# A change to a kernel

A Trainium2 kernel in raw Bass. Each change is traced through the code before it is run; then its result is given, and at the end why.

## The inputs

The reference program's inputs, by name, type and shape:

~~~text
L0_attn_x: float32 [32, 256, 128]
L0_attn_wq: float32 [128, 1024]
L0_attn_wk_down: float32 [128, 64]
L0_attn_wv_down: float32 [128, 64]
L0_attn_wk_up: float32 [32, 128]
L0_attn_wv_up: float32 [32, 128]
L0_attn_wo: float32 [1024, 128]
L0_ffn_switch_w: float32 [128, 8]
L0_ffn_switch_b: float32 [8]
L0_ffn_w1: float32 [8, 128, 512]
L0_ffn_b1: float32 [8, 512]
L0_ffn_w2: float32 [8, 512, 128]
L0_ffn_b2: float32 [8, 128]
L1_attn_w_qkv: float32 [384, 128]
L1_attn_w_out: float32 [128, 128]
L1_attn_b_out: float32 [128]
L1_ffn_w_gate: int32 [384, 128]
L1_ffn_w_up: int32 [384, 128]
L1_ffn_w_down: int32 [128, 384]
L2_attn_ln_gamma: float32 [128]
L2_attn_ln_beta: float32 [128]
L2_attn_W_in: float32 [128, 512]
L2_attn_b_in: float32 [512]
L2_attn_conv_w: float32 [256, 3]
L2_attn_conv_b: float32 [256]
L2_attn_W_delta: float32 [256, 256]
L2_attn_b_delta: float32 [256]
L2_attn_W_out: float32 [256, 128]
L2_attn_b_out: float32 [128]
L2_ffn_W1: float32 [8, 512, 128]
L2_ffn_b1: float32 [8, 512]
L2_ffn_W2: float32 [8, 128, 512]
L2_ffn_b2: float32 [8, 128]
L3_attn_w_in: float32 [256, 128]
L3_attn_b_in: float32 [256]
L3_attn_w_a: float32 [128, 1, 32]
L3_attn_b_a: float32 [128]
L3_attn_w_b: float32 [128, 1, 32]
L3_attn_b_b: float32 [128]
L3_attn_w_out: float32 [128, 256]
L3_attn_b_out: float32 [128]
L3_ffn_wqkv: float32 [2, 128, 1536]
L3_ffn_q_scale: float32 [2, 64]
L3_ffn_k_scale: float32 [2, 64]
L3_ffn_wo: float32 [2, 512, 128]
L3_ffn_ln_g: float32 [2, 128]
L3_ffn_ln_b: float32 [2, 128]
L3_ffn_w1: float32 [2, 128, 682]
L3_ffn_b1: float32 [2, 682]
L3_ffn_w2: float32 [2, 341, 128]
L3_ffn_b2: float32 [2, 128]
~~~

## The kernel

This version passes the check below. Parts that the changes do not touch are left out, as marked.

~~~python
import itertools
from contextlib import ExitStack
from dataclasses import dataclass
import numpy as np
import concourse.bass as bass
from concourse import mybir
F32 = mybir.dt.float32
I32 = mybir.dt.int32
U32 = mybir.dt.uint32
BF16 = mybir.dt.bfloat16
ALU = mybir.AluOpType
ACT = mybir.ActivationFunctionType
AX = mybir.AxisListType
P = 128
B, T = 32, 256
N = B * T
C = 512
ROUNDS = N // (2 * C)
# ... lines 19 to 21 left out
PRIME = 64
HEADS, N_KV, LAT = 8, 2, 32
EXPERTS, FF0 = 8, 512
FT0 = FF0 // P
TOK = N // P
# ... lines 27 to 32 left out
BLK = 32
class Step:
    def __init__(self, sem, by):
        self.sem, self.by, self.base, self.per = sem, by, by * PRIME, 0
        self.inc = (sem, by)
    def at(self, i, n=0):
        first = self.base + (n + 1) * self.by
        return (self.sem, i * (self.per * self.by) + first)
# ... lines 41 to 46 left out
            STEPS[name].base += (name in self.early) * per * STEPS[name].by
    def __exit__(self, *_):
        for name, per in self.per.items():
            STEPS[name].base += self.rounds * per * STEPS[name].by
            STEPS[name].per = 0
STEPS = {}
# ... lines 53 to 59 stand in the diff
    "a4", "g1", "g2", "g3", "g4", "g5", "t_add", "first",
    "spread", "spread_sb", "q_ps", "q_sb", "k_ps", "k_sb", "v_ps", "v_sb", "o_ps", "o_sb",
    "v_mixed", "rawmax", "qt_ps", "qt_sb", "kt_ps", "kt_sb", "ot_ps", "ot_sb",
    "value_ps", "high_ps", "padded", "tapped", "convolved", "value", "gate_ps", "gate", "delta_ps", "tanh", "delta", "b_scan", "swept", "both", "fused", "gelu",
    "kv_ps", "k_exp", "k_relu", "q_exp", "q_relu", "k_phi", "q_phi", "heads_ps", "k_sum", "k_heads", "kv_heads", "num_ps",
    "den_ps", "den", "z_inv",
# ... lines 66 to 69 left out
def cols(i, u, width, parts=2):
    return bass.ds(i * (parts * width) + u * width, width)
def build(nc, a, out):
    ctx = ExitStack()
    with ctx:
# ... lines 75 to 78 left out
        for n in COMPUTE:
            STEPS[n] = Step(ctx.enter_context(nc.semaphore(n)), 1)
        for n in MOVES:
            STEPS[n] = Step(ctx.enter_context(nc.semaphore(n)), 16)
        for n in X_MOVES:
            STEPS[n] = Step(ctx.enter_context(nc.semaphore(n)), 16)
            STEPS[n].base = 0
        for n in POOL_MOVES:
            STEPS[n] = Step(ctx.enter_context(nc.semaphore(n)), 16)
            STEPS[n].base = 0
        m = {
# ... lines 90 to 92 left out
            "ident": keep("ident", [P, P]),
# ... lines 94 to 99 left out
        ps = ctx.enter_context(nc.psum_tensor("banks", [P, 8, C], F32))
# ... lines 101 to 123 left out
def on_chip(nc, mem):
    NUMBER.append(len(NUMBER))
    return lambda name, *shape, dt=F32: mem.enter_context(nc.sbuf_tensor(f"{name}_{NUMBER[-1]}", list(shape), dt))
def carve(area, *shapes):
    views, at = [], 0
# ... lines 129 to 136 left out
    S = STEPS
# ... lines 138 to 140 left out
def bank(ps, n, *shape):
    size = int(np.prod(shape))
    v = ps[:, n, 0:size]
    if len(shape) == 1:
        return v
    names = "abc"[:len(shape)]
    return v.rearrange(f"p ({' '.join(names)}) -> p {' '.join(names)}", **dict(zip(names[1:], shape[1:])))
def start(nc, m, a):
    S = STEPS
    with nc.Block() as block:
# ... lines 151 to 158 left out
        def _(pool):
            pool.memset(m["ident"][:], 0.0).then_inc(S["g1"].sem, 1)
# ... lines 161 to 169 left out
            for qb in range(2):
                pool.affine_select(out=m["causal"][:, qb, :], in_=m["causal"][:, qb, :], compare_op=ALU.is_ge,
                                   fill=NEG, base=qb * P, pattern=[[-1, T]], channel_multiplier=1)
                last = pool.affine_select(out=m["band"][:, qb, :], in_=m["band"][:, qb, :], compare_op=ALU.is_ge,
# ... lines 174 to 182 left out
def layer_norm(nc, ps, m, src, dst, ahead=(), clear=()):
    S, W = STEPS, 4
    R = N // (W * C)
    with ExitStack() as mem:
        buf = on_chip(nc, mem)
# ... lines 188 to 241 left out
def norm_pair(nc, ps, m, src, dst, dst2, gb):
    S, R, W = STEPS, 2 * ROUNDS, 4
    with ExitStack() as mem:
        buf = on_chip(nc, mem)
        rows, rows2 = buf("ln_rows", P, 3, W, P), buf("ln_rows2", P, 3, W, P)
        st, mv = buf("ln_stats", P, 2, 2, W, 6), buf("ln_moments", P, 2, R, W, 2)
        rs, shift = buf("ln_scale", P, 2, R, W), buf("ln_shift", P, R, W)
# ... lines 249 to 252 left out
        with Stage(1, mean=R, squared=R, variance=R, logged=R, deviation=R, centered=R, scaled=R, copied=R, normed=R // 2,
# ... lines 254 to 281 left out
            def _(dve):
                for n in range(R + 4):
                    if n < R:
                        dve.wait_ge(*S["mean"].at(0, n))
                        for t in range(W):
                            last = dve.bn_stats(st[:, 0, n % 2, t], ps[:, n % 3, t * P:(t + 1) * P])
                        last.then_inc(*S["squared"].inc)
                        dve.wait_ge(*S["squared"].at(0, n))
                        for t in range(W):
                            last = dve.bn_aggr(mv[:, 0, n, t], st[:, 0, n % 2, t])
# ... lines 292 to 297 left out
                    if 0 <= n - 2 < R:
                        c = n - 2
                        dve.wait_ge(*S["scaled"].at(0, c))
                        for t in range(W):
                            last = dve.bn_stats(st[:, 1, c % 2, t], rows[:, c % 3, t])
                        last.then_inc(*S["m3"].inc)
                        dve.wait_ge(*S["m3"].at(0, c))
                        for t in range(W):
                            last = dve.bn_aggr(mv[:, 1, c, t], st[:, 1, c % 2, t])
# ... lines 307 to 312 left out
            def _(act):
                act.preload_act_table_set("natural_log_exp_and_others")
                for n in range(R + 6):
# ... lines 316 to 320 left out
                    if 0 <= n - 1 < R:
# ... lines 322 to 326 left out
                        for t in range(W):
                            last = act.activation(rows[:, c % 3, t], ps[:, c % 3, t * P:(t + 1) * P], ACT.Identity,
# ... lines 329 to 346 left out
            def _(pool):
                for c in range(R):
# ... lines 349 to 351 left out
                    for t in range(W):
                        last = pool.tensor_scalar(rows2[:, c % 3, t], rows[:, c % 3, t], mv[:, 1, c, t, 0:1],
# ... lines 354 to 358 left out
def shift_in(pool, dst, src, i, u, width, free, parts=2, first=None):
    S = STEPS
    seqs = width // T
    pool.wait_ge(*free)
    pool.wait_ge(S["first"].sem, PRIME)
    for b in range(seqs):
        at = (i * (parts * width) + u * width if first is None else first) + b * T
        pool.tensor_copy(dst[0:64, b, :], src[0:64, bass.ds(at, T)])
        last = pool.tensor_copy(dst[64:128, b, 1:T], src[64:128, bass.ds(at, T - 1)])
# ... lines 368 to 372 left out
def written_out(rounds, lead, tail, body):
    for i in range(-lead, rounds + tail):
        body(i)
def there(i, n, per, rounds):
    return not isinstance(i, int) or 0 <= i * per + n < rounds * per
def first_layer(nc, ps, m, a):
    with ExitStack() as mem:
        buf = on_chip(nc, mem)
# ... lines 381 to 386 left out
        with ExitStack() as early:
            up_w, bias2 = on_chip(nc, early)("w1b1", P, EXPERTS, FF0 + FT0), on_chip(nc, early)("b2", P, EXPERTS, P)
            late = m["s"][:, N // 2:].rearrange("p (e f) -> p e f", e=EXPERTS)
            with ExitStack() as rows_mem:
                rows = on_chip(nc, rows_mem)("token_rows", P, TOK, P)
# ... lines 392 to 409 left out
def first_norm(nc, ps, m, a, r, w, rows, sorted_x):
    S, R = STEPS, ROUNDS * 2
    with ExitStack() as mem:
        buf = on_chip(nc, mem)
# ... lines 414 to 426 left out
        with Stage(R, mean=1, centered=1, squared=1, variance=1, logged=1, deviation=1, normed=1, turned=1, turned_sb=1,
# ... lines 428 to 430 left out
                pool.tensor_copy(both[:, 0:P], m["ident"][:])
# ... lines 432 to 444 left out
            def _(pe):
                pe.wait_ge(S["g5"].sem, S["g5"].base + 1)
                for c in range(R + 4):
# ... lines 448 to 459 left out
                    if c >= 4:
                        pe.wait_ge(*S["normed"].at(c, -4))
                        pe.wait_ge(*S["v1"].at(c, -6))
                        for k in range(4):
                            b, at = tile_bank(c, k)
                            first = (c - 4) * C + k * P
                            mm = pe.matmul(ps[:, b, at:at + P + EXPERTS], m["xn"][:, first:first + P], both[:],
                                           start=True, stop=True)
                        mm.then_inc(*S["turned"].inc)
            @block.scalar
            def _(act):
                act.preload_act_table_set("natural_log_exp_and_others")
                for c in range(R + 2):
# ... lines 473 to 476 left out
                    if c >= 2:
# ... lines 478 to 482 left out
                        act.activation(sd[:, c % 2], sd[:, c % 2], ACT.Exp, scale=-0.5).then_inc(*S["deviation"].inc)
            @block.vector
            def _(dve):
                for c in range(R + 5):
# ... lines 487 to 491 left out
                    if 5 <= c:
# ... lines 493 to 495 left out
                        dve.wait_ge(*S["turned"].at(n, 0))
                        if n == 0:
                            dve.wait_ge(*early_in)
                        dve.tensor_copy(rows[:, 4 * n:4 * n + 4].rearrange("p (b k) d -> p b k d", b=2), got[:, :, :, 0:P])\
                            .then_inc(*S["turned_sb"].inc)
                        dve.tensor_tensor(r["lg"][:, 4 * n:4 * n + 4].rearrange("p (b k) e -> p b k e", b=2), got[:, :, :, P:],
                                          sb[:].unsqueeze(1).unsqueeze(1).to_broadcast([P, 2, 2, EXPERTS]), ALU.add)\
# ... lines 503 to 509 left out
        with Stage(1, prep=1, prep_sb=1), nc.Block() as block:
# ... lines 511 to 519 left out
            def _(dve):
                low, high, causal = slice(0, 64), slice(64, P), m["causal"]
                dve.tensor_scalar(w["hide"][low, 0], causal[low, 0, 0:P], -1e30, None, ALU.max)
                dve.tensor_scalar(w["hide"][low, 1], causal[low, 1, 64:64 + P], -1e30, None, ALU.max)
                dve.tensor_scalar(w["hide"][high, 0], causal[high, 0, 64:64 + P], -1e30, None, ALU.max)
                dve.tensor_scalar(w["hide"][high, 1], causal[high, 0, 0:P], -1e30, None, ALU.max)
                dve.tensor_copy(w["one"][:], m["ident"][:])
                for c in range(2):
                    dve.tensor_copy(w["wk"][:, c], wkd[:, c * LAT:(c + 1) * LAT].unsqueeze(1).to_broadcast([P, 4, LAT]))
                dve.wait_ge(*S["prep"].at(0, 0))
                dve.tensor_scalar(w["wq"][:].rearrange("p c l -> p (c l)"), ps[:, 0, 0:2 * P], float(P) ** -0.5, None,
                                  ALU.mult)
                dve.tensor_copy(w["wv"][:], bank(ps, 1, 2, P)).then_inc(*S["prep_sb"].inc)
def latent_attention(nc, ps, m, w, first_pair, pairs, move, weights):
    S = STEPS
    W = 3 * P
    with ExitStack() as mem:
        buf = on_chip(nc, mem)
# ... lines 538 to 590 stand in the diff
                                      wide[:, qb, c * P:(c + 1) * P], m["ident"][:])
            mm.then_inc(*S["spread"].inc)
        def pe_project(pe, i, n, w, name):
            for c in range(2):
                mm = pe.matmul(ps[:, 7, c * T:(c + 1) * T], w(c), xf[:, n % 2], start=True, stop=True)
            mm.then_inc(*S[name].inc)
        def pe_out(pe, i, n):
            pe.wait_ge(*S["attended"].at(i, n))
            for c in range(2):
                mm = pe.matmul(ps[:, 7, 0:T], wv[:, c], ot[:, c], start=(c == 0), stop=(c == 1))
            mm.then_inc(*S["o_ps"].inc)
        def pe_v(pe, i, n):
            for tb in range(2):
# ... lines 604 to 642 stand in the diff
                for i in range(-1, pairs + 1):
                    for u in range(2):
                        if here(i, u - 1, 2):
                            pool.wait_ge(*S["rowsum"].at(i, u - 1))
                            pool.wait_ge(*S["spread"].at(i, u - 2))
                            pool.tensor_copy(wide[:].rearrange("p q (h l) -> p (q h) l", l=LAT),
                                             rs[:].rearrange("p q h -> p (q h)").unsqueeze(2)
                                             .to_broadcast([P, 2 * HEADS, LAT])).then_inc(*S["widened"].inc)
                        if here(i, u + 2, 2):
                            at = (i * 2 + 2 * first_pair + u + 2) * T
                            pool.wait_ge(*S["v_ps"].at(i, u))
                            pool.tensor_copy(xf[:, u], m["xn"][:, at:at + T]).then_inc(*S["copied"].inc)
                        if here(i, u, 2):
                            for t in itertools.islice(tiles, TOK // (2 * pairs) - 1):
                                move(pool, t)
                            if here(i, u + 1, 2):
                                pool.wait_ge(*S["q_sb"].at(i, u + 1))
                            move(pool, next(tiles))
                pool.wait_ge(*S["moved0"].at(0, TOK - 1))
            @block.sync
            def _(sp):
                for dst, src in weights:
                    sp.dma_start(dst, src).then_inc(S["loaded"].sem, 16)
                sp.wait_ge(S["loaded"].sem, S["loaded"].base + 16 * len(weights))
# ... lines 667 to 744 stand in the diff
def route(nc, ps, r):
    S = STEPS
    E = EXPERTS
    with ExitStack() as mem:
        buf = on_chip(nc, mem)
        ints = buf("iotas_i", P, E + TOK + TILES + 8, dt=I32)
        nums = buf("iotas", P, E + TOK + TILES + 8)
        rank, starts, tile_no = nums[:, 0:E], nums[:, E:E + TOK], nums[:, E + TOK:]
        before, ones = buf("before", P, P), buf("ones", P, E * TOK)
        mx, oh, ex, big = buf("top", P, TOK), buf("chosen", P, TOK, E), buf("ex", P, TOK, E), buf("first_top", P, TOK)
        cnt, cum, pos = buf("count", P, E, TOK), buf("cum_count", P, E, TOK), buf("pos", P, E, TOK)
        ends, tiles, rows, adj = buf("row_ends", P, E + 1), buf("tile_ends", P, E + 1), buf("rows", P, E), buf("adj", P, E)
# ... lines 757 to 760 left out
        with Stage(1, v1=25, a1=1, m1=1), nc.Block() as block:
# ... lines 762 to 782 left out
            def _(act):
                act.wait_ge(*S["v1"].at(0, 1))
                act.activation(ex[:], lg[:], ACT.Exp).then_inc(*S["a1"].inc)
            @block.vector
            def _(dve):
                dve.wait_ge(S["g5"].sem, S["g5"].base + 2)
                done = S["v1"].inc
                dve.tensor_reduce(mx[:], lg[:], AX.X, ALU.max).then_inc(*done)
# ... lines 791 to 797 left out
                dve.tensor_reduce(big[:], oh[:], AX.X, ALU.max).then_inc(*done)
# ... lines 799 to 802 left out
                dve.tensor_reduce(mx[:], ex[:], AX.X, ALU.add).then_inc(*done)
                dve.wait_ge(*S["v1"].at(0, 5))
                dve.reciprocal(r["prob"][:], mx[:]).then_inc(*done)
                dve.wait_ge(*S["m1"].at(0, 0))
                dve.tensor_copy(cnt[:], bank(ps, 3, TOK, E).rearrange("p k e -> p e k")).then_inc(*done)
# ... lines 808 to 814 left out
                dve.tensor_tensor(rows[:], ends[:, 1:], ends[:, 0:E], ALU.subtract).then_inc(*done)
# ... lines 816 to 848 left out
    S = STEPS
    G, LAG = TILES // 4, 2
    with ExitStack() as mem:
        buf = on_chip(nc, mem)
        xs, xt, ys = buf("rows_in", P, 3, 4, P), buf("rows_turned", P, 2, C), buf("rows_out", P, 2, 4, P)
        w1, w2, hs = buf("w1b1_now", P, 2, FF0 + FT0), buf("w2b2_now", P, 4, FF0 + P), buf("hidden", P, 4, FT0, P)
        with Stage(1, turned=G, copied=G, up=TILES, gated=TILES, act_a=TILES, down=TILES, added=TILES, g1=TILES, g2=TILES,
                   fetched0=G // 3, fetched1=G // 3, fetched2=G // 3, stored0=G // 2, stored1=G // 2), nc.Block() as block:
# ... lines 857 to 928 left out
                    dve.tensor_copy(xt[:, g % 2], ps[:, 0]).then_inc(*S["copied"].inc)
# ... lines 930 to 946 left out
def gate_tokens(nc, ps, m, r, got):
    S, R = STEPS, ROUNDS * 2
    with ExitStack() as mem:
        gate = on_chip(nc, mem)("gate", P, 2, C)
        with Stage(R, silu=1, turned=1, weighed=1, added=1), nc.Block() as block:
            @block.scalar
            def _(act):
                act.preload_act_table_set("silu_and_others")
                for c in range(R):
                    for k in range(4):
                        t = 4 * c + k
                        last = act.activation(got[:, t], got[:, t], ACT.Silu, scale=r["prob"][:, t:t + 1])
# ... lines 959 to 982 left out
def linear_attention(nc, ps, m, weights, ahead):
    S, R = STEPS, 2 * ROUNDS
    KV_AT, Q_AT, HEADS_AT, DEN_AT, OUT_AT = 0, 2, 3, 5, 6
    with ExitStack() as mem:
        buf = on_chip(nc, mem)
        wq, wout, bout = weights
        blocks = buf("blocks", P, P)
# ... lines 990 to 1001 left out
        with Stage(1, kv_ps=R, q_ps=R, k_exp=R, k_relu=R, v_sb=R, q_exp=R, q_relu=R, k_phi=R, q_phi=R, heads_ps=R,
                   k_sum=R, k_heads=R, kv_heads=R, num_ps=R, den_ps=R, den=R, z_inv=R, weighed=R, o_ps=R,
                   o_sb=R), nc.Block() as block:
# ... lines 1005 to 1151 left out
    S, R = STEPS, 2 * ROUNDS
# ... lines 1153 to 1155 left out
        buf = on_chip(nc, mem)
# ... lines 1157 to 1238 left out
def scan_mixer(nc, ps, m, weights):
    S, R = STEPS, 2 * ROUNDS
    IT = INNER // P
    E = T + 1
    with ExitStack() as mem:
        buf = on_chip(nc, mem)
# ... lines 1245 to 1413 left out
    S = STEPS
# ... lines 1415 to 1417 left out
        buf = on_chip(nc, mem)
# ... lines 1419 to 1435 left out
                            sp.wait_ge(S["first"].sem, PRIME)
# ... lines 1437 to 1480 left out
HEAD = 10
def conv_weights(nc, mem, m, area, a):
    buf = on_chip(nc, mem)
    head = carve(area, (HEAD, 2, P))[0]
# ... lines 1485 to 1487 left out
    pairs = [(win, a["L3_attn_w_in"].rearrange("p (q e) -> p q e", q=2)),
             (wout, a["L3_attn_w_out"].rearrange("(q p) h -> p q h", p=P)),
             (bi[:], a["L3_attn_b_in"]), (bo[:], column(a["L3_attn_b_out"]))]
    W = 3 * BLK
# ... lines 1492 to 1504 left out
def conv_mixer(nc, ps, m, weights, ahead):
    S = STEPS
    SEQS, K = 16, T // BLK
    R = B // SEQS
    ZS, OUTS = SEQS, SEQS // 2
    CS = C // (SEQS * K)
    SETS = BLK // CS
    with ExitStack() as mem:
        buf = on_chip(nc, mem)
        head, rest, bi, bt, bo, win, wout = weights
# ... lines 1515 to 1567 left out
                        act.wait_ge(S["first"].sem, PRIME)
# ... lines 1569 to 1615 left out
def local_attention(nc, ps, m, weights, ahead, ffn_weights, after, out):
    S = STEPS
    QW = HEADS * DH
    R = TOK // 4
    with ExitStack() as mem:
        buf = on_chip(nc, mem)
        wqkv, wo, rope, qks = weights
        tab = buf("rope_scaled", P, 2, 4, DH)
        hide, one = buf("hide", P, 2, 2, P, dt=BF16), buf("ident_bf", P, P, dt=BF16)
# ... lines 1625 to 1627 left out
        qt, kt = buf("qt", P, 2, 4, P), buf("kt", P, 2, 4, T)
        va, vm = buf("v_tok", P, 4, QW), buf("v_mixed", P, QW)
        pr, pt = buf("probs", P, 2, HEADS, P), buf("probs_t", P, 2, C)
        nr, nm = buf("minus_raw", P, HEADS), buf("minus_max", P, 2, HEADS)
        sums, rs = buf("row_sums", P, 2, HEADS), buf("inv_sums", P, HEADS)
        o, ot = buf("attended_tok", P, QW), buf("ot", P, 4, P)
# ... lines 1634 to 1643 left out
        def here(i, n, per=4):
            return there(i, n, per, R)
# ... lines 1646 to 1660 left out
        def pe_scores(pe, i, k):
            tb, b0 = k % 2, 2 * (k % 2)
            pe.wait_ge(*S["qt_sb"].at(i, k))
            pe.wait_ge(*S["kt_sb"].at(i, k))
            pe.wait_ge(*S["exps"].at(i, 2 * (k - 2) + 1))
            for par in range(2):
                rows = slice(64 * par, 64 * par + 64)
                for w in range(2):
                    pe.matmul(bank(ps, b0 + par, 4, P)[64 * w:64 * w + 64], one[rows, rows],
                              hide[rows, tb, w:w + 1].to_broadcast([64, 4, P]), start=True, stop=False)
            keys = kt[:, k // 2].rearrange("p c (w t) -> p c w t", t=WINDOW)
            for c in range(4):
                for par in range(2):
                    rows = slice(64 * par, 64 * par + 64)
                    for w in range(2):
                        if tb == 0:
                            near = keys[rows, c, 0:2]
                        else:
                            near = keys[rows, c, 2:4] if w else keys[rows, c, 2:0:-1]
                        mm = pe.matmul(ps[64 * w:64 * w + 64, b0 + par, c * P:(c + 1) * P],
                                       qt[rows, k % 2, c, 64 * w:64 * w + 64], near, start=False, stop=(c == 3))
            mm.then_inc(*S["scores"].inc)
        def pe_turn(pe, i, k, h):
            pe.wait_ge(*S["exps"].at(i, 2 * k + h))
            pe.wait_ge(*S["turned_sb"].at(i, 2 * k + h - 1))
            for n in range(4):
                mm = pe.transpose(ps[:, 4, n * P:(n + 1) * P], pr[:, k % 2, 4 * h + n], m["ident"][:])
            mm.then_inc(*S["turned"].inc)
        def pe_mix(pe, i, k, h):
            tb = k % 2
            pe.wait_ge(*S["turned_sb"].at(i, 2 * k + h))
            if h == 0:
                pe.wait_ge(*S["attended"].at(i, k - 1))
                pe.wait_ge(*S["v_sb"].at(i, k))
                if tb:
                    pe.wait_ge(*S["v_mixed"].at(i, k // 2))
            for n in range(4):
                at = slice((4 * h + n) * DH, (4 * h + n + 1) * DH)
                for w in range(2):
                    mm = pe.matmul(ps[64 * w:64 * w + 64, 5, at], pt[:, h, n * P + 64 * w:n * P + 64 * w + 64],
                                   vm[:, at] if tb and not w else va[:, k % 4, at], start=True, stop=True)
            mm.then_inc(*S["mixed"].inc)
        def pe_project(pe, i, k, n, j, name):
            pe_free(pe, i, k, j)
            w = "qkv".index(name) * QW
            pe.wait_ge(*S["copied"].at(i, n // 2))
            pe.matmul(ps[:, misc(k, j)], hf[:, n // 2 % 2, 0, n % 2 * P:(n % 2 + 1) * P], wqkv[:, w:w + QW],
                      start=True, stop=True).then_inc(*S[name + "_ps"].inc)
# ... lines 1709 to 1719 left out
        per.update(copied=2, v_mixed=2, exps=8, turned=8, turned_sb=8, mixed=8)
# ... lines 1721 to 1749 left out
                def slot(i, k):
                    if here(i, k + 1):
                        heads = by_head(st[:, (k + 1) % 4, QW:])
                        pool.wait_ge(*S["rnorm"].at(i, k + 1))
                        pool.wait_ge(*S["rotated"].at(i, k + 1))
                        pool.tensor_tensor(heads, heads, rn[:, (k + 1) % 4, 8:].unsqueeze(2).to_broadcast([P, HEADS, DH]),
                                           ALU.mult).then_inc(*S["unit"].inc)
                    if here(i, k + 2):
                        pool.wait_ge(*S["q_sb"].at(i, k + 2))
                        pool.wait_ge(*S["k_sb"].at(i, k + 2))
                        pool.wait_ge(*S["rotated"].at(i, k))
                        cross(i, k, 0)
                        if here(i, k):
                            pool.wait_ge(*S["rowmax"].at(i, k))
                        cross(i, k, 1).then_inc(*S["crossed"].inc)
                    if k % 2 and here(i, k):
                        pool.wait_ge(*S["v_sb"].at(i, k))
                        pool.wait_ge(*S["mixed"].at(i, 2 * (k - 2) + 1))
                        if here(i, k + 1):
                            pool.wait_ge(*S["unit"].at(i, k + 1))
                        if here(i, k + 2):
                            pool.wait_ge(*S["crossed"].at(i, k + 2))
                        pool.tensor_copy(vm[0:64], va[0:64, k % 4])
                        pool.tensor_copy(vm[64:128], va[64:128, k % 4 - 1]).then_inc(*S["v_mixed"].inc)
                        pool.wait_ge(*S["v_mixed"].at(i, k // 2))
                    if k % 2 == 0 and here(i, k + 4):
                        first = (i * 2 + k // 2 + 2) * T
                        pool.wait_ge(*S["unit"].at(i, k + 1))
                        pool.wait_ge(*S["crossed"].at(i, k + 2))
                        shift_in(pool, hf[:, k // 2], m["xn"], i, 0, T, S["v_ps"].at(i, k + 1), first=first)
                        pool.wait_ge(*S["copied"].at(i, k // 2 + 2))
# ... lines 1781 to 1784 left out
                def slot(i, k):
                    if here(i, k):
                        pe_scores(pe, i, k)
                    if here(i, k + 1):
                        pe_turn_qk(pe, i, k, QT_AT, "qt")
                    if here(i, k - 3):
                        pe_free(pe, i, k, OUT_AT)
                        pe.wait_ge(*S["ot_sb"].at(i, k - 3))
                        for c in range(4):
                            mm = pe.matmul(ps[:, misc(k, OUT_AT), 0:P], wo[:, c], ot[:, c], start=(c == 0), stop=(c == 3))
                        mm.then_inc(*S["o_ps"].inc)
                    if here(i, k + 3):
                        pe_project(pe, i, k, k + 3, Q_AT, "q")
                    if here(i, k - 1):
                        pe_turn(pe, i, k - 1, 0)
                    if here(i, k + 1):
                        pe_turn_qk(pe, i, k, KT_AT, "kt")
                    if here(i, k + 3):
                        pe_project(pe, i, k, k + 3, K_AT, "k")
                    if here(i, k - 1):
                        pe_turn(pe, i, k - 1, 1)
                    if here(i, k + 1):
                        pe_project(pe, i, k, k + 1, V_AT, "v")
                    if here(i, k - 2):
                        pe_free(pe, i, k, OT_AT)
                        pe.wait_ge(*S["attended"].at(i, k - 2))
                        for c in range(4):
                            mm = pe.transpose(ps[:, misc(k, OT_AT), c * P:(c + 1) * P], o[:, c * P:(c + 1) * P],
                                              m["ident"][:])
                        mm.then_inc(*S["ot_ps"].inc)
                    if here(i, k - 1):
                        pe_mix(pe, i, k - 1, 0)
                        pe_mix(pe, i, k - 1, 1)
# ... lines 1818 to 1821 left out
                def exps(i, k, heads):
                    for head in heads:
                        c, par = divmod(head, 2)
                        last = act.activation(pr[:, k % 2, head], ps[:, 2 * (k % 2) + par, c * P:(c + 1) * P], ACT.Exp,
                                              scale=rn[:, k % 4, head:head + 1], bias=nm[:, k % 2, 4 * par + c:4 * par + c + 1],
                                              accum_out=sums[:, k % 2, head:head + 1])
                    return last
# ... lines 1829 to 1858 left out
                        exps(i, k, range(2, 4)).then_inc(*S["exps"].inc)
# ... lines 1860 to 1876 left out
                        exps(i, k, range(4, 8)).then_inc(*S["exps"].inc)
# ... lines 1878 to 1891 left out
                dve.tensor_copy(one[:], m["ident"][:]).then_inc(S["g5"].sem, 1)
                dve.wait_ge(S["g5"].sem, S["g5"].base + 3)
                def turned(i, k, h):
                    dve.wait_ge(*S["turned"].at(i, 2 * k + h))
                    dve.wait_ge(*S["mixed"].at(i, 2 * (k - 1) + h))
                    dve.tensor_copy(pt[:, h], ps[:, 4]).then_inc(*S["turned_sb"].inc)
# ... lines 1898 to 1922 left out
                        dve.wait_ge(S["first"].sem, PRIME)
# ... lines 1924 to 1954 left out
    buf = on_chip(nc, mem)
# ... lines 1956 to 1969 left out
def gelu_ffn(nc, ps, m, mem, weights, ready, LR, out, hs_home, h_home, rows_home, wide_home):
    S, R = STEPS, 2 * ROUNDS
    FT = 3
    OUT_AT, ROWS_AT, BACK_AT = 7, 0, 1
    GATE_AT, UP_AT = (3, 5), (4, 6)
    buf = on_chip(nc, mem)
    w1, w2, b1, b2, gb = weights
    hs, h, rows = carve(hs_home, (3, 2, T))[0], carve(h_home, (4, C))[0], carve(rows_home, (2, 4, P))[0]
    gg, hd, gate = carve(wide_home, (3, C), (3, C), (2, C))
    st, mv = buf("ln_stats", P, 2, 4, 6), buf("ln_moments", P, R, 4, 2)
    rs, shift = buf("ln_scale", P, R, 4), buf("ln_shift", P, R, 4)
# ... lines 1981 to 1997 left out
        pool.memset(hs[:], 0.0).then_inc(S["first"].sem, 1)
        pool.wait_ge(S["first"].sem, S["first"].base + 1)
# ... lines 2000 to 2186 left out
~~~

## The check

Each version is built for the chip and then run in the instruction-level simulator with its race detector on. The run must end, and the outputs must be finite and agree with the reference within bounds. A version can fail by a data race, a semaphore race, a deadlock, NaN or inf, wrong values, a read of memory that it has not written, or a refusal by the build. The simulator fills memory that was never written with NaN and refuses most reads of bytes that still belong to an earlier tile.

## Change 1, to the kernel above

~~~diff
--- before.py
+++ after.py
@@ -53,7 +53,7 @@
 NUMBER = []
 COMPUTE = [
     "mean", "centered", "squared", "variance", "deviation", "logged", "scaled", "normed", "copied",
-    "projected", "freed_act", "freed_dve", "scores", "masked", "rowmax", "exps", "turned", "turned_sb",
+    "projected", "freed_act", "freed_dve", "scores", "masked", "rowmax", "exps", "turned", "lead_sb", "turned_sb",
     "mixed", "rowsum", "widened", "attended", "table", "sumsq", "rnorm", "straight", "crossed", "rotated", "unit",
     "up", "act_a", "act_b", "gated", "down", "silu", "weighed", "added", "prep", "prep_sb",
     "m1", "m2", "m3", "m4", "v1", "v2", "v3", "v4", "v5", "v6", "v7", "v8", "v9", "a1", "a2", "a3",
@@ -538,53 +538,61 @@
         wq, wk, wv, wvd, hide, one = (w[n] for n in ("wq", "wk", "wv", "wvd", "hide", "one"))
         xf = buf("xf", P, 2, T)
         qt, kt, v = buf("qt", P, 2, 2, T), buf("kt", P, 2, 2, T), buf("v_tok", P, 2, 2, N_KV * LAT)
-        pr, nm, pt = buf("probs", P, 2, 2, W), buf("minus_max", P, 2, 2, 2), buf("probs_t", P, 4, 2, W)
+        pr, nm, pt = buf("probs", P, 2, 4, W), buf("minus_max", P, 2, 2, 2, 2), buf("probs_t", P, 2, 4, W)
         sums, rs = buf("row_sums", P, 2, 2, HEADS), buf("inv_sums", P, 2, HEADS)
         wide = buf("inv_wide", P, 2, HEADS * LAT)
         rt, ot = buf("inv_spread", P, 2 * T), buf("ot", P, 2, T)
         def here(i, n, per):
             return there(i, n, per, pairs)
-        def pe_scores(pe, i, j):
-            u, c, s = j % 8 // 4, j % 4 // 2, j % 2
-            pe.wait_ge(*S["exps"].at(i, j - 2))
-            if j % 4 == 0:
-                pe.wait_ge(*S["k_sb"].at(i, j // 4))
-                pe.wait_ge(*S["q_sb"].at(i, j // 4))
-            b0 = 2 * s
-            for e in range(2):
-                rows = slice(32 * (2 * s + e), 32 * (2 * s + e) + 32)
-                pe.matmul(ps[:, b0 + e, P:W], qt[rows, u, c, P:T], kt[rows, u, c, :], start=True, stop=False)
-            for e in range(2):
-                rows = slice(32 * (2 * s + e), 32 * (2 * s + e) + 32)
-                pe.matmul(ps[:, b0 + e, 0:P], qt[rows, u, c, 0:P], kt[rows, u, c, 0:P], start=False, stop=False)
-            for e in range(2):
-                rows = slice(64 * e, 64 * e + 64)
-                for h in range(2):
-                    mm = pe.matmul(bank(ps, b0 + e, 3, P)[64 * h:64 * h + 64, ::2], one[rows, rows],
-                                   hide[rows, h:h + 1].to_broadcast([64, 2, P]), start=False, stop=True)
-            mm.then_inc(*S["scores"].inc)
-        def pe_turn(pe, i, j):
-            pe.wait_ge(*S["exps"].at(i, j))
-            pe.wait_ge(*S["turned_sb"].at(i, j - 1))
-            for e in range(2):
-                for k in range(3):
-                    mm = pe.transpose(ps[:, 4 + e, k * P:(k + 1) * P], pr[:, j % 2, e, k * P:(k + 1) * P], m["ident"][:])
+        def blocks(x, g, t):
+            return x[:, g % 2].rearrange("p h w -> p (h w)")[:, 4 * t * P:4 * (t + 1) * P]
+        def pe_scores(pe, i, g):
+            u, c = g % 4 // 2, g % 2
+            pe.wait_ge(*S["exps"].at(i, g - 1))
+            if c == 0:
+                pe.wait_ge(*S["k_sb"].at(i, g // 2))
+                pe.wait_ge(*S["q_sb"].at(i, g // 2))
+            for r in range(4):
+                rows = slice(32 * r, 32 * r + 32)
+                pe.matmul(ps[:, r, P:W], qt[rows, u, c, P:T], kt[rows, u, c, :], start=True, stop=False)
+            for r in range(4):
+                rows = slice(32 * r, 32 * r + 32)
+                pe.matmul(ps[:, r, 0:P], qt[rows, u, c, 0:P], kt[rows, u, c, 0:P], start=False, stop=False)
+            for s in range(2):
+                for e in range(2):
+                    rows = slice(64 * e, 64 * e + 64)
+                    for h in range(2):
+                        mm = pe.matmul(bank(ps, 2 * s + e, 3, P)[64 * h:64 * h + 64, ::2], one[rows, rows],
+                                       hide[rows, h:h + 1].to_broadcast([64, 2, P]), start=False, stop=True)
+                mm.then_inc(*S["scores"].inc)
+        def pe_turn(pe, i, g, t):
+            if t == 0 and not here(i, g + 1, 4):
+                pe.wait_ge(*S["exps"].at(i, g))
+            if t == 2:
+                pe.wait_ge(*S["lead_sb"].at(i, g))
+            else:
+                pe.wait_ge(*S["turned_sb"].at(i, 2 * (g - 1) + t))
+            for k in range(4):
+                mm = pe.transpose(ps[:, 4 + (g + t) % 2, k * P:(k + 1) * P], blocks(pr, g, t)[:, k * P:(k + 1) * P],
+                                  m["ident"][:])
             mm.then_inc(*S["turned"].inc)
         def pe_mix(pe, i, g):
             u, c = g % 4 // 2, g % 2
+            pe.wait_ge(*S["lead_sb"].at(i, g))
             pe.wait_ge(*S["turned_sb"].at(i, 2 * g + 1))
-            pe.wait_ge(*S["v_sb"].at(i, g // 2))
             if c == 0:
+                pe.wait_ge(*S["v_sb"].at(i, g // 2))
                 pe.wait_ge(*S["attended"].at(i, g // 2 - 1))
             for kb in range(2):
                 for r in range(4):
                     mm = pe.matmul(ps[32 * r:32 * r + 32, 6, c * T + kb * P:(c + 1) * T], v[:, u, kb, c * LAT:(c + 1) * LAT],
-                                   pt[:, (2 * g + r // 2) % 4, r % 2, kb * T:T + kb * P], start=(kb == 0), stop=(kb == 1))
+                                   pt[:, g % 2, r, kb * T:T + kb * P], start=(kb == 0), stop=(kb == 1))
             mm.then_inc(*S["mixed"].inc)
         def pe_spread(pe, i, n):
             pe.wait_ge(*S["widened"].at(i, n))
-            if here(i, n + 2, 2):
-                pe.wait_ge(*S["k_sb"].at(i, n + 2))
+            pe.wait_ge(*S["o_sb"].at(i, n - 1))
+            if here(i, n + 1, 2):
+                pe.wait_ge(*S["v_sb"].at(i, n + 1))
             for c in range(2):
                 for qb in range(2):
                     mm = pe.transpose(ps[:, 7, (2 * c + qb) * P:(2 * c + qb + 1) * P],
@@ -604,39 +612,42 @@
                 mm = pe.matmul(ps[:, 7, T + tb * 64:T + (tb + 1) * 64], xf[:, n % 2, tb * P:(tb + 1) * P], wvd[:],
                                start=True, stop=True)
             mm.then_inc(*S["v_ps"].inc)
-        names = dict(copied=2, scores=8, rowmax=8, exps=8, turned=8, turned_sb=8, mixed=4, rowsum=2, widened=2, spread=2,
+        names = dict(copied=2, scores=8, rowmax=8, exps=4, turned=12, lead_sb=4, turned_sb=8, mixed=4, rowsum=2, widened=2, spread=2,
                      spread_sb=2, attended=2, q_ps=2, q_sb=2, k_ps=2, k_sb=2, v_ps=2, v_sb=2, o_ps=2, o_sb=2)
         with Stage(pairs, **names), Stage(1, moved0=TOK), nc.Block() as block:
             @block.tensor
             def _(pe):
-                def body(i):
-                    for t in range(8):
-                        u, at = t // 4, t % 4
-                        if here(i, t + 1, 8):
-                            pe_scores(pe, i, t + 1)
-                        if here(i, t - 1, 8):
-                            pe_turn(pe, i, t - 1)
-                        if t % 2 and here(i, (t - 3) // 2, 4):
-                            pe_mix(pe, i, (t - 3) // 2)
-                        if at == 0 and here(i, u - 1, 2):
-                            pe_spread(pe, i, u - 1)
-                        if at == 1 and here(i, u + 1, 2):
-                            pe.wait_ge(*S["k_sb"].at(i, u + 1))
+                def slot(i, g):
+                    u = g // 2
+                    if here(i, g - 2, 4):
+                        pe_mix(pe, i, g - 2)
+                    if here(i, g, 4):
+                        pe_scores(pe, i, g)
+                    if here(i, g - 1, 4):
+                        pe_turn(pe, i, g - 1, 0)
+                    if g % 2 == 0 and here(i, u - 1, 2):
+                        pe_spread(pe, i, u - 1)
+                    if g % 2 == 1 and here(i, u + 1, 2):
+                        pe.wait_ge(*S["k_sb"].at(i, u + 1))
+                        pe_project(pe, i, u + 1, lambda c: wq[:, c], "q_ps")
+                    if here(i, g - 1, 4):
+                        pe_turn(pe, i, g - 1, 1)
+                        pe_turn(pe, i, g - 1, 2)
+                    if g % 2 == 0 and here(i, u + 1, 2):
+                        pe.wait_ge(*S["copied"].at(i, u + 1))
+                        if here(i, u - 1, 2):
                             pe.wait_ge(*S["spread_sb"].at(i, u - 1))
-                            pe_project(pe, i, u + 1, lambda c: wq[:, c], "q_ps")
-                        if at == 2:
-                            if here(i, u + 1, 2):
-                                pe.wait_ge(*S["q_sb"].at(i, u + 1))
-                            if here(i, u - 1, 2):
-                                pe_out(pe, i, u - 1)
-                            if here(i, u + 1, 2):
-                                pe_v(pe, i, u + 1)
-                        if at == 3 and here(i, u + 2, 2):
-                            pe.wait_ge(*S["o_sb"].at(i, u - 1))
-                            pe.wait_ge(*S["v_sb"].at(i, u + 1))
-                            pe.wait_ge(*S["copied"].at(i, u + 2))
-                            pe_project(pe, i, u + 2, lambda c: wk[:, c].rearrange("p r l -> p (r l)"), "k_ps")
-                written_out(pairs, 1, 1, body)
+                        elif here(i, u, 2):
+                            pe.wait_ge(*S["v_sb"].at(i, u))
+                        pe_project(pe, i, u + 1, lambda c: wk[:, c].rearrange("p r l -> p (r l)"), "k_ps")
+                    if g % 2 == 1:
+                        if here(i, u + 1, 2):
+                            pe.wait_ge(*S["q_sb"].at(i, u + 1))
+                        if here(i, u - 1, 2):
+                            pe_out(pe, i, u - 1)
+                        if here(i, u + 1, 2):
+                            pe_v(pe, i, u + 1)
+                written_out(pairs, 1, 1, lambda i: [slot(i, g) for g in range(4)])
             @block.gpsimd
             def _(pool):
                 tiles = iter(range(TOK))
@@ -667,78 +678,83 @@
             @block.scalar
             def _(act):
                 act.preload_act_table_set("exp_and_others")
-                def exps(i, j):
-                    u, c, s = j % 8 // 4, j % 4 // 2, j % 2
-                    act.wait_ge(*S["rowmax"].at(i, j))
-                    act.wait_ge(*S["turned"].at(i, j - 2))
-                    if j % 4 == 0:
-                        act.wait_ge(*S["rowsum"].at(i, j // 4 - 2))
-                    for e in range(2):
-                        head = 4 * c + 2 * s + e
-                        for qb in range(2):
-                            span = slice(qb * P, P + qb * T)
-                            last = act.activation(pr[:, j % 2, e, span], ps[:, 2 * s + e, span], ACT.Exp,
-                                                  bias=nm[:, s, qb, e:e + 1], accum_out=sums[:, u, qb, head:head + 1])
+                def exps(i, g):
+                    u, c = g % 4 // 2, g % 2
+                    act.wait_ge(*S["turned"].at(i, 3 * (g - 2) + 2))
+                    if c == 0:
+                        act.wait_ge(*S["rowsum"].at(i, g // 2 - 2))
+                    for s in range(2):
+                        act.wait_ge(*S["rowmax"].at(i, 2 * g + s))
+                        for e in range(2):
+                            for qb in range(2):
+                                span = slice(qb * P, P + qb * T)
+                                head = 4 * c + 2 * s + e
+                                last = act.activation(pr[:, g % 2, 2 * s + e, span], ps[:, 2 * s + e, span], ACT.Exp,
+                                                      bias=nm[:, g % 2, s, qb, e:e + 1],
+                                                      accum_out=sums[:, u, qb, head:head + 1])
                     last.then_inc(*S["exps"].inc)
-                def body(i):
-                    for t in range(8):
-                        u, at = t // 4, t % 4
-                        if here(i, t, 8):
-                            exps(i, t)
-                        if at == 0 and here(i, u - 1, 2):
-                            act.wait_ge(*S["spread"].at(i, u - 1))
-                            act.wait_ge(*S["attended"].at(i, u - 2))
-                            act.activation(rt[:], ps[:, 7], ACT.Copy).then_inc(*S["spread_sb"].inc)
-                        if at == 1 and here(i, u + 1, 2):
-                            act.wait_ge(*S["q_ps"].at(i, u + 1))
-                            act.wait_ge(*S["scores"].at(i, 4 * u - 1))
-                            act.activation(qt[:, 1 - u], bank(ps, 7, 2, T), ACT.Copy).then_inc(*S["q_sb"].inc)
-                        if at == 2:
-                            if here(i, u - 1, 2):
-                                act.wait_ge(*S["o_ps"].at(i, u - 1))
-                            if here(i, u + 1, 2):
-                                act.wait_ge(*S["v_ps"].at(i, u + 1))
-                                act.wait_ge(*S["mixed"].at(i, 2 * u - 1))
-                                act.activation(v[:, 1 - u], ps[:, 7, T:T + P].rearrange("p (t l) -> p t l", t=2),
-                                               ACT.Copy).then_inc(*S["v_sb"].inc)
-                            if here(i, u - 1, 2):
-                                act.wait_ge(S["first"].sem, PRIME)
-                                act.activation(m["s"][:, bass.ds((i * 2 + 2 * first_pair + u - 1) * T, T)], ps[:, 7, 0:T], ACT.Copy)\
-                                    .then_inc(*S["o_sb"].inc)
-                written_out(pairs, 1, 1, body)
+                def slot(i, g):
+                    u = g // 2
+                    if g % 2 == 0 and here(i, u, 2):
+                        act.wait_ge(*S["v_ps"].at(i, u))
+                        act.wait_ge(*S["mixed"].at(i, 2 * (u - 2) + 1))
+                        act.activation(v[:, u % 2], ps[:, 7, T:T + P].rearrange("p (t l) -> p t l", t=2),
+                                       ACT.Copy).then_inc(*S["v_sb"].inc)
+                    if g % 2 == 0 and here(i, u - 2, 2):
+                        act.wait_ge(*S["o_ps"].at(i, u - 2))
+                        act.wait_ge(S["first"].sem, PRIME)
+                        act.activation(m["s"][:, bass.ds((i * 2 + 2 * first_pair + u - 2) * T, T)], ps[:, 7, 0:T], ACT.Copy)\
+                            .then_inc(*S["o_sb"].inc)
+                    if g % 2 == 1 and here(i, u + 1, 2):
+                        act.wait_ge(*S["k_ps"].at(i, u + 1))
+                        act.activation(kt[:, 1 - u], bank(ps, 7, 2, T), ACT.Copy).then_inc(*S["k_sb"].inc)
+                    if here(i, g - 1, 4):
+                        act.wait_ge(*S["turned"].at(i, 3 * (g - 1)))
+                        act.wait_ge(*S["mixed"].at(i, g - 3))
+                        act.activation(blocks(pt, g - 1, 0), ps[:, 4 + (g - 1) % 2], ACT.Copy).then_inc(*S["lead_sb"].inc)
+                    if here(i, g, 4):
+                        exps(i, g)
+                written_out(pairs, 1, 1, lambda i: [slot(i, g) for g in range(4)])
             @block.vector
             def _(dve):
-                def rowmax(i, j):
-                    s = j % 2
-                    dve.wait_ge(*S["scores"].at(i, j))
-                    dve.wait_ge(*S["exps"].at(i, j - 2))
-                    dve.tensor_reduce(nm[:, s, 0], ps[:, 2 * s:2 * s + 2, 0:P], AX.X, ALU.max, negate=True)
-                    dve.tensor_reduce(nm[:, s, 1], ps[:, 2 * s:2 * s + 2, P:W], AX.X, ALU.max, negate=True)\
-                        .then_inc(*S["rowmax"].inc)
-                def body(i):
-                    for t in range(8):
-                        u, at = t // 4, t % 4
-                        if at == 0 and here(i, u - 1, 2):
-                            dve.wait_ge(*S["exps"].at(i, t - 1))
-                            dve.wait_ge(*S["widened"].at(i, u - 2))
-                            dve.reciprocal(rs[:], sums[:, 1 - u]).then_inc(*S["rowsum"].inc)
-                        if at == 2 and here(i, u - 1, 2):
-                            dve.wait_ge(*S["mixed"].at(i, 2 * u - 1))
-                            dve.wait_ge(*S["spread_sb"].at(i, u - 1))
-                            dve.wait_ge(*S["o_ps"].at(i, u - 2))
-                            dve.tensor_tensor(ot[:], bank(ps, 6, 2, T), rt[:].rearrange("p (c t) -> p c t", c=2), ALU.mult)\
-                                .then_inc(*S["attended"].inc)
-                        if here(i, t + 1, 8):
-                            rowmax(i, t + 1)
-                        if here(i, t - 1, 8):
-                            dve.wait_ge(*S["turned"].at(i, t - 1))
-                            dve.wait_ge(*S["mixed"].at(i, (t - 5) // 2))
-                            dve.tensor_copy(pt[:, (t - 1) % 4], ps[:, 4:6, 0:W]).then_inc(*S["turned_sb"].inc)
-                        if at == 3 and here(i, u + 2, 2):
-                            dve.wait_ge(*S["k_ps"].at(i, u + 2))
-                            dve.wait_ge(*S["scores"].at(i, t))
-                            dve.tensor_copy(kt[:, u], bank(ps, 7, 2, T)).then_inc(*S["k_sb"].inc)
-                written_out(pairs, 1, 1, body)
+                def rowmax(i, g, s):
+                    dve.wait_ge(*S["scores"].at(i, 2 * g + s))
+                    dve.wait_ge(*S["exps"].at(i, g - 2))
+                    for qb in range(2):
+                        last = dve.tensor_reduce(nm[:, g % 2, s, qb], ps[:, 2 * s:2 * s + 2, qb * P:P + qb * T], AX.X,
+                                                 ALU.max, negate=True)
+                    last.then_inc(*S["rowmax"].inc)
+                def turned(i, g, t):
+                    dve.wait_ge(*S["turned"].at(i, 3 * g + t))
+                    if t == 1:
+                        dve.wait_ge(*S["mixed"].at(i, g - 2))
+                    dve.tensor_copy(blocks(pt, g, t), ps[:, 4 + (g + t) % 2]).then_inc(*S["turned_sb"].inc)
+                def slot(i, g):
+                    u = g // 2
+                    if g % 2 == 0 and here(i, u - 1, 2):
+                        dve.wait_ge(*S["exps"].at(i, g - 1))
+                        dve.wait_ge(*S["widened"].at(i, u - 2))
+                        dve.reciprocal(rs[:], sums[:, 1 - u]).then_inc(*S["rowsum"].inc)
+                    if g % 2 == 1 and here(i, u - 1, 2):
+                        dve.wait_ge(*S["mixed"].at(i, 2 * u - 1))
+                        dve.wait_ge(*S["spread_sb"].at(i, u - 1))
+                        dve.wait_ge(*S["o_ps"].at(i, u - 2))
+                        dve.tensor_tensor(ot[:], bank(ps, 6, 2, T), rt[:].rearrange("p (c t) -> p c t", c=2), ALU.mult)\
+                            .then_inc(*S["attended"].inc)
+                    if here(i, g, 4):
+                        rowmax(i, g, 0)
+                        rowmax(i, g, 1)
+                    if g % 2 == 0 and here(i, u - 1, 2):
+                        dve.wait_ge(*S["spread"].at(i, u - 1))
+                        dve.wait_ge(*S["attended"].at(i, u - 2))
+                        dve.tensor_copy(rt[:], ps[:, 7]).then_inc(*S["spread_sb"].inc)
+                    if g % 2 == 1 and here(i, u + 1, 2):
+                        dve.wait_ge(*S["q_ps"].at(i, u + 1))
+                        dve.tensor_copy(qt[:, 1 - u], bank(ps, 7, 2, T)).then_inc(*S["q_sb"].inc)
+                    if here(i, g - 1, 4):
+                        turned(i, g - 1, 1)
+                        turned(i, g - 1, 2)
+                written_out(pairs, 1, 1, lambda i: [slot(i, g) for g in range(4)])
         S["loaded"].base += 16 * len(weights)
 def tile_rows(dram, first, count):
     return dram[:].rearrange("(t p) d -> p t d", p=P)[:, bass.ds(first, count), :]
~~~

### Trace

1. Hunks in order.
- `COMPUTE` gains `lead_sb`.
- Buffers: `pr` becomes [P,2,4,384], `nm` [P,2,2,2,2], and `pt` [P,2,4,384], the same bytes as before.
- PE helpers work per group g of four heads: scores go to banks 0-3, three transposes to banks 4/5, mix to bank 6, and `pe_spread` has new waits on bank 7.
- `names`: `exps=4`, `turned=12`, `lead_sb=4`.
- The PE body becomes `slot(i, g)`.
- ACT now does the v, o, kt and lead copies and the exps.
- DVE now does rowsum, attended, rowmax, the `rt` and `qt` copies and two turned copies.

Below, G = 4i+g and U = 2i+u.

2. Counts against `names`. `pe_scores` increments twice per group (8 per round). Rowmax fires for s=0,1 (8). `exps` fires once per group (4). `pe_turn` runs for t=0,1,2 (12, index 3g+t). `lead_sb` fires once (4) and `turned_sb` twice (8, index 2g for t=1 and 2g+1 for t=2). Each semaphore has a single incrementing engine: `spread_sb` and `q_sb` now DVE, `k_sb` and `lead_sb` ACT. All counts match, so the base advance at stage exit stays right. `lead_sb` gets its semaphore through the `COMPUTE` loop.

3. Scores banks. Could PE overwrite bank r while it is being read? `pe.wait_ge(*S["exps"].at(i, g - 1))` precedes every write, and exps(g-1) itself waited on both rowmax halves. After the s=0 increment, PE still writes banks 2,3 while DVE reads 0,1; those are different banks. ACT reads 0,1 after rowmax 2g while DVE reads 2,3. In each bank the order is start=True on P:W, then start=False on 0:P (bits clear, so overwrite), then the mask adds on blocks 0 and 2. Four different row tiles write four different banks. The mask for bank 1 (rows 64:128) follows the rows 0:64 mask, which shares rows with r=1's matmul, so overlap on bank 1 is less likely. Closed.

4. Transposes in banks 4/5. Group g uses g%2, (g+1)%2, g%2. Take g=4: t=0 in bank 4, last used by (3,1); its wait is `turned_sb` index 2·3+0, exactly (3,1). t=1 in bank 5, last used by (3,2); it waits for index 7, exactly (3,2). t=2 reuses bank 4 and waits `lead_sb(4)`. Does `pr` have its data? `if t == 0 and not here(i, g + 1, 4)` skips the exps wait only where scores(g+1) ran; slot G issues scores(G) before turn(G-1,0), and that waited exps(G-1). For the last group scores(G) is absent and the wait is explicit.

5. Layout. `blocks` flattens 4·384 = 1536 columns into three runs of 512, matching `ps[:, bank]` of 512. Flat block 3r+k stays at head r, block k after transposing. Mix reads kb=0 at 0:256 (key block 0, both query blocks) and kb=1 at 256:384, writing columns c·T+P onward. Correct. A group number of -1 or -2 inside slot(i,0) or slot(i,1) gives parity 1 or 0 under Python modulo, and u=1, as required.

6. Reuse of `pr`, `pt`, `nm`, `sums`. exps(g) waits turned 3(g-2)+2, the last reader of `pr[:, g % 2]`. Lead in slot G writes group G-1 and waits mixed(G-3), the previous reader of that half; DVE's t=1 copy waits mixed(g-2), and t=2 follows it. Rowmax waits exps(g-2). With c=0, exps waits rowsum(U-2) before reusing `sums[:, u]`. Mix waits both `lead_sb(g)` and `turned_sb(2g+1)`, so all three blocks are there; for c=1, the c=0 mix on the same queue already waited `v_sb`.

7. Removed waits: the `qt` copy lost its scores wait, and so did `kt`. Is the write after the old reads? `qt[:, 1 - u]` for U+1 was last read by scores(G-2), G=2U+1. The copy waits `q_ps`; PE issued that projection after scores(G), which waited exps(G-1), which needs rowmax and hence scores(G-1) complete. For `kt`, k_ps comes from slot G-1 after scores(G-1), which waited exps(G-2), hence scores(G-2). The chain holds through semaphores; the Trainium skill's PSUM page also says matmuls complete in program order.

8. Bank 7. In an even slot, spread(U-1) waits `o_sb(U-2)` and `v_sb(U)`; k(U+1) waits `spread_sb(U-1)`. In an odd slot, q(U+1) waits `k_sb(U+1)`; out(U-1) and v(U+1) wait `q_sb(U+1)`. ACT then reads v(U+1), whose increment follows out(U-1) on PE, and after it o(U-1). So ACT never reads o while PE writes v.
- First trips: U=-1, k(0) has nothing pending. U=0 has no spread, and `elif here(i, u, 2)` waits v_sb(0) before k(1).
- Last: at U=2·pairs, spread waits o_sb(U-2), with no v to wait for. out(2·pairs-1) waits attended, which waited spread_sb. o(2·pairs-1) is copied at U=2·pairs+1, inside the tail round.

`rt` is rewritten after attended(U-2), and attended waits `spread_sb(U-1)`. `ot` waits `o_ps(U-2)`. Bank 6 is rewritten by the c=0 mix only after attended(g//2-1).

9. Deadlock, steady slot G. PE needs lead_sb(G-2), turned_sb(2(G-2)+1), exps(G-1), k_sb and q_sb, all from slot G-1 or earlier.
- Odd G: ACT's kt copy needs k_ps from PE slot G-1, then lead needs turn(G-1,0), issued before PE blocks on `k_sb`. DVE's attended needs mixed(G-2), PE's first item, and spread_sb from slot G-1; rowmax needs scores(G); the q copy needs q_ps, before turns 1 and 2. PE's turn 2 needs lead_sb(G-1), which ACT issues before exps(G). Out's attended is early on DVE.
- Even G: PE's spread needs widened(U-1), from rowsum(U-1) at the head of DVE's slot on exps(G-1). Pool reaches it after q_sb(U), slot G-1. ACT's o and v copies need PE slot G-1 only. DVE's spread_sb comes after rowmax(G), whose scores precede the spread.
- copied(U+1) comes from Pool's iteration U-1, after v_ps(U-1).

No cycle. The `move` body is left out and untouched.

10. Legality and space. ACT and DVE both read PSUM and write F32 SBUF; `nm` output [P,2] matches the reduce of [P,2,span]. `pr` grows by 6144 bytes per partition and `nm` by 32; the other allocations are left out, so no total can be formed.

11. Weighing. No ordering, count or layout fault was found. The riskiest new access is the `qt`/`kt` rewrite without a scores wait, closed by `pe.wait_ge(*S["exps"].at(i, g - 1))` ahead of the projections on PE. The remaining doubt is the unseen SBUF total and the hidden Stage lines. The forecast is a pass.

Verdict before the run: it passes the check (chance of passing: 83 in 100).

### Result

The version passed the check. It also gave the right result on a Trainium2 chip.

## Why change 1 passed

A near version failed with a data race:

~~~text
RaceCondition: Single-core race (core 0)
READ(probs_6) without proper synchronization with prior op WRITE(probs_6) which is Activation instruction #375, but this READ is only synchronized with Activation instructions through #374.
Prior Instruction I-3483 : ACT Activation wait:S[rowmax]>=127 out=[dt.float32@probs_6_set+1536:[[3072, 128], [1, 128]], dt.float32@row_sums_6_set+20:[[32, 128], [1, 1]]] in=[dt.float32@banks_set:[[4096, 128], [1, 128]], dt.float32@minus_max_6_set+8:[[16, 128], [1, 1]], 1, 0] func=ActivationFunctionType.Exp 
[cut]
~~~

From that version to this one:

~~~diff
--- before.py
+++ after.py
@@ -567,4 +567,6 @@
                 mm.then_inc(*S["scores"].inc)
         def pe_turn(pe, i, g, t):
+            if t == 0 and not here(i, g + 1, 4):
+                pe.wait_ge(*S["exps"].at(i, g))
             if t == 2:
                 pe.wait_ge(*S["lead_sb"].at(i, g))
~~~

The weak place is the read of `pr` by `pe_turn`. The old helper waited `S["exps"].at(i, j)` on every call; the new one drops that, because in each slot `pe_scores(pe, i, g)` comes before `pe_turn(pe, i, g - 1, 0)` and waits `exps` of group g-1. The last group has no scores after it. There `if t == 0 and not here(i, g + 1, 4)` adds the wait, and t=1 and t=2 follow on the same queue.

The near version lacks those two lines. Its message names a READ of `probs_6` not ordered after an Exp. The write starts at +1536, which is 4·384, so g is odd; `row_sums_6` +20 is u=1, qb=0, head 4, so c=1. That is the last group of a round, as the final group is. The only reader of `pr` in the printed function is the PE transpose in `pe_turn`; the cut message does not show the reading instruction.

The deciding rule comes from the code and the message: a reader on another engine needs a wait for the writer's completion. The Trainium skill's architecture overview says the same, that engines synchronize only through semaphores. Bank reuse holds too: `turned_sb` 2(g-1)+t and `lead_sb(g)` each name the previous reader of the bank.

The trace in hindsight. Step 4 decided it: it saw that the exps wait is skipped only where scores of the next group ran, and that the last group waits explicitly. That is the line the near version lacks.

Step 9 is too broad in "k_sb and q_sb, all from slot G-1 or earlier", which holds only for the waits in `pe_mix` and `pe_scores`. In odd slots PE waits `k_sb` and `q_sb` of u+1, which ACT and DVE increment in the same slot G; the bullet below it handles both correctly, so no cycle follows.

Step 3 rested on a guess, "less likely", for row tiles meeting in bank 1, and omitted bank 2, where rows 64:96 are followed by a mask from rows 0:64. The chip run gave right values. Space, left open in step 10, is settled by the build.

To carry over. When a consumer's wait is removed because an earlier instruction on its queue already waits for the same producer, check the trips where that earlier instruction is skipped, above all the last one.
